# Moving the light-row ELU and its mask from VectorE to ScalarE and TensorE, with the sum formed in PSUM

A Trainium2 kernel in raw Bass, reviewed for correctness before it was run.

## The reference

~~~python
import numpy as np
import jax
import jax.numpy as jnp
def _softmax(x, axis=-1):
    return jax.nn.softmax(x, axis=axis)
def _gelu(x):
    return jax.nn.gelu(x, approximate=True)
def _silu(x):
    return jax.nn.silu(x)
def _sigmoid(x):
    return jax.nn.sigmoid(x)
def _layernorm(x, axis=-1, eps=1e-05):
    m = jnp.mean(x, axis=axis, keepdims=True)
    v = jnp.var(x, axis=axis, keepdims=True)
    return (x - m) / jnp.sqrt(v + eps)
def _scatter_add(tgt, idx, src, axis=0):
    return tgt.at[idx].add(src)
def _segment_sum(src, seg, n):
    return jax.ops.segment_sum(src, seg, n)
kernel_name = 'mk_adj_preln_d2_adj_r2_489404'
def setup_inputs(seed: int=0):
    np.random.seed(seed)
    _w = jnp.asarray
    def _rec_inputs():
        import jax
        import jax.numpy as jnp
        _gk = jax.random.key(seed)
        x = -0.0002928 + 1 * jax.random.normal(jax.random.fold_in(_gk, 1), (8192, 256), jnp.float32)
        _a = jax.random.bernoulli(jax.random.fold_in(_gk, 2), 0.000244141, (8192, 8192))
        adj = _a.astype(jnp.int32)
        return (x, adj)
    x, adj = _rec_inputs()
    def _L0_gnn_setup():
        import jax, jax.numpy as jnp
        import numpy as np
        N = 4096
        D_IN = 256
        D_OUT = 256
        key = jax.random.key(seed)
        k1, k2, k3, k4 = jax.random.split(key, 4)
        node_feats = jax.random.normal(k1, (N, D_IN), dtype=jnp.float32)
        adj_matrix = jax.random.randint(k2, (N, N), 0, 2, dtype=jnp.int32)
        w_self = jax.random.normal(k3, (D_OUT, D_IN), dtype=jnp.float32) * D_IN ** (-0.5)
        w_neigh = jax.random.normal(k4, (D_OUT, D_IN), dtype=jnp.float32) * D_IN ** (-0.5)
        return {'node_feats': node_feats, 'adj_matrix': adj_matrix, 'w_self': w_self, 'w_neigh': w_neigh}
    _L0_gnn_all = _L0_gnn_setup()
    _L0_gnn_in = {k: v for k, v in _L0_gnn_all.items() if k in ('w_self', 'w_neigh')}
    del _L0_gnn_all
    def _L1_gnn_setup():
        import jax, jax.numpy as jnp
        import numpy as np
        NEG_SLOPE = 0.2
        N, IN_DIM, OUT_DIM, N_HEADS = (2048, 256, 256, 4)
        D_K = OUT_DIM // N_HEADS
        key = jax.random.key(seed)
        k1, k2, k3, k4, k5 = jax.random.split(key, 5)
        H = jax.random.normal(k1, (N, IN_DIM), dtype=jnp.float32)
        A = jax.random.randint(k2, (N, N), 0, 2, dtype=jnp.int32)
        W = jax.random.normal(k3, (IN_DIM, OUT_DIM), dtype=jnp.float32) * (1.0 / np.sqrt(IN_DIM))
        a_l = jax.random.normal(k4, (N_HEADS, D_K), dtype=jnp.float32) * 0.1
        a_r = jax.random.normal(k5, (N_HEADS, D_K), dtype=jnp.float32) * 0.1
        return {'H': H, 'A': A, 'W': W, 'a_l': a_l, 'a_r': a_r}
    _L1_gnn_all = _L1_gnn_setup()
    _L1_gnn_in = {k: v for k, v in _L1_gnn_all.items() if k in ('W', 'a_l', 'a_r')}
    del _L1_gnn_all
    return {'x': x, 'adj': adj, 'L0_gnn_w_self': _L0_gnn_in['w_self'], 'L0_gnn_w_neigh': _L0_gnn_in['w_neigh'], 'L1_gnn_W': _L1_gnn_in['W'], 'L1_gnn_a_l': _L1_gnn_in['a_l'], 'L1_gnn_a_r': _L1_gnn_in['a_r']}
def reference(x, adj, L0_gnn_w_self, L0_gnn_w_neigh, L1_gnn_W, L1_gnn_a_l, L1_gnn_a_r):
    import jax
    import jax.numpy as jnp
    def _L0_gnn_ref(node_feats, adj_matrix, w_self, w_neigh):
        import jax, jax.numpy as jnp
        import numpy as np
        N = 4096
        D_IN = 256
        D_OUT = 256
        adj_f = adj_matrix.astype(node_feats.dtype)
        s = adj_f @ node_feats[:, 0]
        has_neigh = jnp.sum(adj_matrix, axis=1) > 0
        s = jnp.where(has_neigh, s, jnp.zeros_like(s))
        neigh_term = s[:, None] * jnp.sum(w_neigh, axis=1)[None, :]
        return jax.nn.relu(node_feats @ w_self.T + neigh_term)
    def _L1_gnn_ref(H, A, W, a_l, a_r):
        import jax, jax.numpy as jnp
        import numpy as np
        NEG_SLOPE = 0.2
        N, IN_DIM, OUT_DIM, N_HEADS = (2048, 256, 256, 4)
        D_K = OUT_DIM // N_HEADS
        n = H.shape[0]
        mask = A + jnp.eye(n, dtype=A.dtype) > 0
        Wh = (H @ W).reshape(n, N_HEADS, D_K)
        sl = jnp.einsum('nhd,hd->nh', Wh, a_l)
        sr = jnp.einsum('nhd,hd->nh', Wh, a_r)
        e = jax.nn.leaky_relu(sl[:, :, None] + sr.T[None, :, :], negative_slope=NEG_SLOPE)
        e = jnp.where(mask[:, None, :], e, -jnp.inf)
        alpha = jnp.nan_to_num(jax.nn.softmax(e, axis=2), nan=0.0)
        out = jnp.einsum('nhm,mhd->nhd', alpha, Wh).reshape(n, OUT_DIM)
        return jax.nn.elu(out)
    h = jnp.maximum(_layernorm(x, axis=-1), 0.0)
    x = x + _L0_gnn_ref(h, adj, L0_gnn_w_self, L0_gnn_w_neigh)
    h = jnp.maximum(_layernorm(x, axis=-1), 0.0)
    x = x + _L1_gnn_ref(h, adj, L1_gnn_W, L1_gnn_a_l, L1_gnn_a_r)
    return x
_drawn_inputs = setup_inputs
def setup_inputs(seed=0):
    import zlib
    import numpy as np
    out = dict(_drawn_inputs(seed))
    spreads = {}
    factors = {'L1_gnn_a_l': 32.675}
    for name, (base, spread) in spreads.items():
        noise = np.random.default_rng([zlib.crc32(name.encode()), seed]).standard_normal(out[name].shape)
        drawn = base * np.exp(spread * noise) if base else spread * noise
        out[name] = jnp.asarray(drawn.astype(out[name].dtype))
    for name, factor in factors.items():
        out[name] = (out[name] * factor).astype(out[name].dtype)
    return out
~~~

## The kernel before

This version passed the check below.

Parts that the change does not touch are left out, as marked.

~~~python
from contextlib import ExitStack
import concourse.bass as bass
from concourse import mybir
import numpy as np
F32 = mybir.dt.float32
I32 = mybir.dt.int32
U32 = mybir.dt.uint32
ALU = mybir.AluOpType
ACT = mybir.ActivationFunctionType
AX = mybir.AxisListType
P = 128
EPS = 1e-5
SLOPE = 0.2
RING = 3
RING2 = 4
PEELED = 3
SENT = 8
SLOTS = 16
ALWAYS = 6
CAND = SLOTS + 1
LIGHT = 4
ABSENT = 65536.0
FAR = 1e30
def preln_gnn_gat_kernel(nc, x, adj, w_self, w_neigh, w_gat, a_l, a_r, out):
    N, D = x.shape
    HEADS, DK = a_l.shape
    TILES = N // P
    HALF = N // 2
    DC = D // P
    ROW = D + 2 * HEADS
    SR, SL = D, D + HEADS
    XCH = 8
    assert D == 2 * P and HEADS * DK == D
    SORT, UPD, SCORE, MIX = 4, 2, 4, 4
    KEY0 = HALF - 0.5
    OVF, SORTED = 7, 23
    KEYS = SORTED + SLOTS
    PACKED = LIGHT + 1
    EMPTY = KEY0 + 0.5 - N
    h0_dram = nc.dram_tensor("h0_table", [N, 1], F32, kind="Internal").ap()
    keys_dram = nc.dram_tensor("keys_table", [N, SLOTS], F32, kind="Internal").ap()
    row_dram = nc.dram_tensor("row_table", [N, ROW], F32, kind="Internal").ap()
    x_tiles = x.rearrange("(t p) d -> p t d", p=P)
    with ExitStack() as ctx:
        def sb(name, shape, dt=F32):
            return ctx.enter_context(nc.sbuf_tensor(name, shape, dt))
        def ps(name):
            return ctx.enter_context(nc.psum_tensor(name, [P, 512], F32))
        def sem(name):
            return ctx.enter_context(nc.semaphore(name))
# ... lines 51 to 53 left out
        A = [big[:, s * (HALF + SENT):(s + 1) * (HALF + SENT)] for s in range(2 * RING)]
# ... lines 55 to 61 left out
        G = [of_big(PACKED, ROW) for _ in range(RING2)]
# ... lines 63 to 66 left out
        X = sb("x_rows", [P, TILES, D])
# ... lines 68 to 108 left out
        hT = ring("hT", [P, D])
        y = ring("low", [P, D])
        g = ring("g", [P, D])
        gT = ring("gT", [P, D])
        st1 = ring("st1_", [P, 6])
        mv1 = ring("mv1_", [P, 2])
        sd1 = ring("sd1_", [P, 1])
        rs1 = ring("rs1_", [P, 1])
        nm1 = ring("nm1_", [P, 1])
        rows = ring("rows", [P, ROW])
        nbr_last = sb("nbr_last", [P, SLOTS], U32)
        sc = ring("scores", [P, PACKED, HEADS], depth=RING2)
        sc2 = ring("leaky", [P, PACKED, HEADS], depth=RING2)
        mx = ring("mx", [P, HEADS], depth=RING2)
        pr = ring("probs", [P, PACKED, HEADS], depth=RING2)
        den = ring("den", [P, HEADS], depth=RING2)
        rden = ring("rden", [P, HEADS], depth=RING2)
        light = sb("light", [P, TILES])
        heavy_id = [sb(f"heavy_id{q}", [P, 1], U32) for q in range(2)]
        heavy_lists = [sb(f"heavy_lists{q}", [P, SLOTS], U32) for q in range(2)]
        heavy_pairs = sb("heavy_pairs", [1, 1], I32)
        most_due = sb("most_due", [1, 1], I32)
        p_u = [ps(f"p_u{i}") for i in range(RING)]
        p_hT, p_gT, p_row, p_cnt = ps("p_hT"), ps("p_gT"), ps("p_row"), ps("p_cnt")
        x_in = [sem(f"x_in{i}") for i in range(TILES // XCH)]
        w_in = sem("w_in")
        adj_in = [sem(f"adj_in{i}") for i in range(2 * RING)]
        sentinels = sem("sentinels")
        consts = sem("consts")
        pool_consts = sem("pool_consts")
        stat0_done, ln0_step, sd0_done, h0_done = sem("stat0_done"), sem("ln0_step"), sem("sd0_done"), sem("h0_done")
        h0_turned, h0_copied, h0_out = sem("h0_turned"), sem("h0_copied"), sem("h0_out")
        w_turned, w_copied, wa_step = sem("w_turned"), sem("w_copied"), sem("wa_step")
        vs_done, vs_copied = sem("vs_done"), sem("vs_copied")
# ... lines 143 to 159 left out
        def steps(depth):
            rounds = TILES // depth
            def num(k, r):
                return k * depth + r
            def later_round(k):
                return not isinstance(k, int) or k > 0
            def run(eng, *stages):
                def step(k, r):
                    for stage, lag in stages:
# ... lines 169 to 182 left out
        def ask_filled(pool, ask, tile_due, j=ALWAYS):
            if j < SLOTS:
                with pool.If(tile_due > 16 * j):
                    ask(j)
                    ask_filled(pool, ask, tile_due, j + 1)
        def x_tile(k, r):
            return X[:, bass.ds(num(k, r), 1), :].rearrange("p a d -> p (a d)")
        with nc.Block() as block:
# ... lines 191 to 210 left out
            def _(pool):
                nc.gpsimd.memset(ident[:], 0.0).then_inc(pool_consts, 1)
                nc.gpsimd.iota(rown[:], [[-P, TILES]], base=0, channel_multiplier=-1,
                               allow_small_or_imprecise_dtypes=True).then_inc(pool_consts, 1)
                nc.gpsimd.iota(mcol[:], [[1, P]], base=0, channel_multiplier=0,
                               allow_small_or_imprecise_dtypes=True).then_inc(pool_consts, 1)
                pool.wait_ge(pool_consts, 3)
                nc.gpsimd.affine_select(out=ident[:], in_=ident[:], compare_op=ALU.not_equal, fill=1.0,
# ... lines 219 to 221 left out
                def gather(k, r):
# ... lines 223 to 232 left out
                    def ask(j):
                        nc.gpsimd.indirect_dma_start(
                            out=h0g[r][:, j:j + 1], out_offset=None, in_=h0_dram[:, :],
                            in_offset=bass.IndirectOffsetOnAxis(ap=nbr[r][:, j:j + 1], axis=0),
                            bounds_check=N - 1, oob_is_err=False).then_inc(h0_in[r], 16)
                    for j in range(ALWAYS):
                        ask(j)
# ... lines 240 to 243 left out
            def _(dve):
# ... lines 245 to 271 left out
                ln(nc.vector.tensor_tensor(h0c[:], h0c[:], nmr0[:], ALU.add), 6)
                nc.vector.tensor_scalar(h0c[:], h0c[:], 0.0, None, ALU.max).then_inc(h0_done, 1)
                dve.wait_ge(w_in, 16 * 5)
                dve.wait_ge(consts, 1)
# ... lines 276 to 329 left out
            def _(act):
# ... lines 331 to 335 left out
                for i, dst in enumerate((wselfT[:], wneighT)):
                    act.wait_ge(w_turned, i + 1)
                    nc.scalar.copy(dst.rearrange("p c d -> p (c d)"), p_u[i][:]).then_inc(w_copied, 1)
                act.wait_ge(vs_done, 1)
                nc.scalar.copy(vsum[:], p_u[2][:, 0:D]).then_inc(vs_copied, 1)
                act.wait_ge(ln0_step, 3)
                nc.scalar.activation(tmp0[:], tmp0[:], ACT.Sqrt, bias=eps[:], scale=1.0 / D).then_inc(sd0_done, 1)
                act.wait_ge(h0_turned, 1)
                nc.scalar.copy(h0r[:], p_cnt[0:TILES, 0:P]).then_inc(h0_copied, 1)
# ... lines 345 to 359 left out
                def list_neighbours(k, r):
# ... lines 361 to 364 left out
                    sorted_keys = keys[r][:, SORTED:KEYS]
                    nc.scalar.activation(nbr[r][:], sorted_keys, ACT.Copy, bias=KEY0, scale=-1.0).then_inc(nbr_ready, 1)
                    nc.scalar.copy(keys_all[:, bass.ds(t, 1), :].rearrange("p a j -> p (a j)"), sorted_keys
                                   ).then_inc(keys_kept, 1)
                def keep_counts(k, r):
# ... lines 370 to 376 left out
                    nc.scalar.activation(more[0:1, bass.ds(t, 1)], degree[0:1, bass.ds(t, 1)], ACT.Relu,
                                         bias=due_bias[0:1, :], scale=16.0).then_inc(more_ready, 1)
                    act.wait_ge(more_ready, t + 1)
                    nc.scalar.activation(due[0:1, bass.ds(t, 1)], more[0:1, bass.ds(t, 1)], ACT.Copy, bias=16.0 * ALWAYS
                                         ).then_inc(due_ready, 1)
                def first_norm(k, r):
# ... lines 383 to 385 left out
                    nc.scalar.activation(h[r][:], x_tile(k, r), ACT.Relu, bias=nmr0[:, bass.ds(t, 1)],
                                         scale=rstd0[:, bass.ds(t, 1)]).then_inc(h_ready, 1)
                    act.wait_ge(h_turned, t + 1)
                    if later_round(k):
                        act.wait_ge(u_ready, t - RING + 1)
                    nc.scalar.copy(hT[r][:], p_hT[:, 0:D]).then_inc(hT_ready, 1)
                def sum_neighbours(k, r):
                    t = num(k, r)
# ... lines 394 to 397 left out
                    act.wait_ge(s_summed, t + 1)
                    nc.scalar.activation(sdiag[r][:], ident[:], ACT.Copy, scale=svec[r][:]).then_inc(sdiag_ready, 1)
                def deviation(k, r):
                    act.wait_ge(mv_ready, num(k, r) + 1)
                    nc.scalar.activation(sd1[r][:], mv1[r][:, 1:2], ACT.Sqrt, bias=eps[:]).then_inc(sd_ready, 1)
                def second_norm(k, r):
                    t = num(k, r)
# ... lines 405 to 426 left out
            def _(pe):
# ... lines 428 to 440 left out
                pe.wait_ge(h0_done, 1)
                nc.tensor.transpose(p_cnt[0:TILES, 0:P], h0c[:], ident[:]).then_inc(h0_turned, 1)
                pe.wait_ge(h0_copied, 1)
                pe.wait_ge(vs_copied, 1)
                pe.wait_ge(wa_step, 4 * DC)
                def count(k, r):
                    t = num(k, r)
                    pe.wait_ge(valid_ready, t + 1)
                    if not (isinstance(t, int) and t == 0):
                        pe.wait_ge(due_ready, t)
                    nc.tensor.matmul(p_cnt[:, 0:KEYS], ones[:], valid[r][:], start=True, stop=True).then_inc(counted, 1)
                def turn_first(k, r):
                    t = num(k, r)
# ... lines 454 to 459 left out
                def first_product(k, r):
# ... lines 461 to 467 left out
                    pe.wait_ge(sdiag_ready, t + 1)
                    nc.tensor.matmul(p_u[r][:, 0:D], sdiag[r][:], vsum[:], start=False, stop=True).then_inc(u_ready, 1)
                def table_rows(k, r):
                    t = num(k, r)
# ... lines 472 to 490 left out
        D_STEPS = 7
# ... lines 492 to 502 left out
        with nc.Block() as block:
# ... lines 504 to 553 left out
            def _(act):
                def norms(i, t):
                    wait_alone(act, d_in, (i + 1) * 16 * 5)
                    nc.scalar.activation(h[0][:], x_at(t), ACT.Relu, bias=nmr0[:, bass.ds(t, 1)],
                                         scale=rstd0[:, bass.ds(t, 1)]).then_inc(d_h, 1)
                    act.wait_ge(d_hT, i + 1)
                    nc.scalar.copy(hT[0][:], p_hT[:, 0:D]).then_inc(d_hT_copied, 1)
                    act.wait_ge(d_stats, i + 1)
                    nc.scalar.activation(sd1[0][:], mv1[0][:, 1:2], ACT.Sqrt, bias=eps[:]).then_inc(d_sd, 1)
                    wait_alone(act, d_norm, i + 1)
                    nc.scalar.activation(g[0][:], x_at(t), ACT.Relu, bias=nm1[0][:], scale=rs1[0][:]).then_inc(d_g, 1)
                    act.wait_ge(d_gT, i + 1)
                    nc.scalar.copy(gT[0][:], p_gT[:, 0:D]).then_inc(d_gT_copied, 1)
# ... lines 567 to 574 left out
            def _(pe):
                def products(i, t):
                    pe.wait_ge(d_h, i + 1)
                    for c in range(DC):
                        last = nc.tensor.transpose(p_hT[:, c * P:(c + 1) * P], h[0][:, c * P:(c + 1) * P], ident[:])
                    last.then_inc(d_hT, 1)
                    pe.wait_ge(d_hT_copied, i + 1)
                    for c in range(DC):
                        last = nc.tensor.matmul(p_u[0][:, 0:D], hT[0][:, c * P:(c + 1) * P], wselfT[:, c, :],
                                                start=(c == 0), stop=(c == DC - 1))
                    last.then_inc(d_u, 1)
                    pe.wait_ge(d_g, i + 1)
                    for c in range(DC):
                        last = nc.tensor.transpose(p_gT[:, c * P:(c + 1) * P], g[0][:, c * P:(c + 1) * P], ident[:])
                    last.then_inc(d_gT, 1)
                    pe.wait_ge(d_gT_copied, i + 1)
                    for c in range(DC):
                        last = nc.tensor.matmul(p_row[:, 0:ROW], gT[0][:, c * P:(c + 1) * P], wx[:, c, :],
                                                start=(c == 0), stop=(c == DC - 1))
                    last.then_inc(d_row, 1)
                each_dense_tile(pe, products)
        table_step, pack_step, masked = sem("table_step"), sem("pack_step"), sem("masked")
        tiles_counted, counts_copied, ranked, packed = sem("tiles_counted"), sem("counts_copied"), sem("ranked"), sem("packed")
        spread, pack_ready, keys_out = sem("spread"), sem("pack_ready"), sem("keys_out")
        lists_ready, self_in = sem("lists_ready"), [sem(f"self_in{i}") for i in range(RING2)]
        rows_in = [sem(f"rows_in{i}") for i in range(RING2)]
        score_step, shifted, exp_done = sem("score_step"), sem("shifted"), sem("exp_done")
        mix_step, mixed, mixed_exp, low_ready = sem("mix_step"), sem("mixed"), sem("mixed_exp"), sem("low_ready")
        res_step, res_ready = sem("res_step"), sem("res_ready")
        res_out = [sem(f"res_out{i}") for i in range(RING2)]
        lists, mixv, low, res = nbr + [nbr_last], h + hT[0:1], y + hT[1:2], g + hT[2:3]
        num, later_round, run = steps(RING2)
        w_keys_in, w_rows_in, w_x_in, w_out = ([sem(f"{n}{q}") for q in range(2)]
                                               for n in ("w_keys_in", "w_rows_in", "w_x_in", "w_out"))
        tri_step, w_lists_ready, w_step = (sem(n) for n in ("tri_step", "w_lists_ready", "w_step"))
        w_ids_free, w_ids_ready = sem("w_ids_free"), sem("w_ids_ready")
        w_shifted, w_exp_done, w_mixed, w_mixed_exp, w_low_ready, w_res_ready = (
            sem(f"w_{n}") for n in ("shifted", "exp_done", "mixed", "mixed_exp", "low_ready", "res_ready"))
        HEAVY_STEPS = 11
        ROUND = 1.5 * 2 ** 23
        before, heavy, after, place, block_no, place_in, id_key = (of_big(TILES) for _ in range(7))
        idf = of_big(TILES + 2)
        penalty = of_big(TILES, PACKED)
        gone = of_big(TILES, LIGHT)
# ... lines 619 to 622 left out
        HG = [of_big(CAND, ROW) for _ in range(2)]
# ... lines 624 to 636 left out
                with eng.Fori(0, count) as i:
                    body(i)
        with nc.Block() as block:
            @block.sync
            def _(sp):
                sp.dma_start(keys_dram.rearrange("(t p) j -> p t j", p=P), keys_all[:]).then_inc(keys_out, 16)
                def own_rows(k, r):
                    t = num(k, r)
                    if later_round(k):
                        sp.wait_ge(mixed, t - RING2 + 1)
                    sp.dma_start(G[r][:, 0, :], row_dram[bass.ds(t * P, P), :]).then_inc(self_in[r], 16)
                def write(k, r):
                    t = num(k, r)
                    sp.wait_ge(res_ready, t + 1)
                    sp.dma_start(out[bass.ds(t * P, P), :], res[r][:]).then_inc(res_out[r], 16)
                run(sp, (own_rows, 0), (write, 4))
                sp.wait_ge(keys_out, 16)
                for r in range(RING2):
                    sp.wait_ge(res_out[r], 16 * len(range(r, TILES, RING2)))
            @block.gpsimd
            def _(pool):
                nc.gpsimd.memset(earlier, 1.0).then_inc(tri_step, 1)
                pool.wait_ge(tri_step, 1)
                nc.gpsimd.affine_select(out=earlier, in_=earlier, compare_op=ALU.is_gt, fill=0.0,
                                        base=0, pattern=[[1, P]], channel_multiplier=-1).then_inc(tri_step, 1)
                def gather(k, r):
                    t = num(k, r)
                    wait_alone(pool, lists_ready, t + 1)
                    if later_round(k):
                        wait_alone(pool, mixed, t - RING2 + 1)
                    for j in range(LIGHT):
                        nc.gpsimd.indirect_dma_start(
                            out=G[r][:, j + 1, :], out_offset=None, in_=row_dram[:, :],
                            in_offset=bass.IndirectOffsetOnAxis(ap=lists[r][:, j:j + 1], axis=0),
                            bounds_check=N - 1, oob_is_err=False).then_inc(rows_in[r], 16)
                run(pool, (gather, 0))
                pool.wait_ge(keys_out, 16)
                def from_table(table, dst, ids, signal):
                    nc.gpsimd.indirect_dma_start(
                        out=dst, out_offset=None, in_=table[:, :], in_offset=bass.IndirectOffsetOnAxis(ap=ids, axis=0),
                        bounds_check=N - 1, oob_is_err=False).then_inc(signal, 16)
                def heavy_pair(i):
                    wait_alone(pool, w_ids_ready, i * 2 + 2)
# ... lines 680 to 693 left out
                    for r in range(RING2):
                        pool.wait_ge(res_out[r], 16 * len(range(r, TILES, RING2)))
                    for q in range(2):
                        from_table(out, w_x[q], heavy_id[q][:], w_x_in[q])
                    for q in range(2):
                        wait_alone(pool, w_res_ready, i * 2 + q + 1)
                        nc.gpsimd.indirect_dma_start(
                            out=out[:, :], out_offset=bass.IndirectOffsetOnAxis(ap=heavy_id[q][:], axis=0), in_=w_res[q],
                            in_offset=None, bounds_check=N - 1, oob_is_err=False).then_inc(w_out[q], 16)
                    for q in range(2):
                        wait_alone(pool, w_out[q], (i + 1) * 16)
                    pool.sem_inc(w_ids_free, 1)
                each_heavy_pair(pool, heavy_pair)
            @block.tensor
            def _(pe):
                pe.wait_ge(pack_step, 1)
                nc.tensor.matmul(p_hT[0:TILES, 0:P], heavy, ones[:], start=True, stop=True).then_inc(tiles_counted, 1)
                pe.wait_ge(tri_step, 2)
                nc.tensor.matmul(p_gT[:, 0:TILES], earlier, heavy, start=True, stop=False)
                pe.wait_ge(counts_copied, 1)
                nc.tensor.matmul(p_gT[:, 0:TILES], tiles_before[0:TILES, :], earlier[0:TILES, 0:TILES],
                                 start=False, stop=True).then_inc(ranked, 1)
                nc.tensor.matmul(p_cnt[:, 0:TILES], ones[:], heavy, start=True, stop=True).then_inc(ranked, 1)
                pe.wait_ge(spread, 1)
                for t in range(TILES):
                    last = nc.tensor.matmul(p_row[:, 0:TILES], hot_place[:, t, :], hot_block[:, t, :],
                                            start=(t == 0), stop=(t == TILES - 1))
                last.then_inc(packed, 1)
            @block.scalar
            def _(act):
                act.wait_ge(tiles_counted, 1)
                nc.scalar.copy(tiles_before[0:TILES, :], p_hT[0:TILES, 0:P]).then_inc(counts_copied, 1)
                def list_rows(k, r):
                    t = num(k, r)
                    if later_round(k):
                        act.wait_ge(mixed, t - RING2 + 1)
                    nc.scalar.activation(lists[r][:], keys_all[:, bass.ds(t, 1), :].rearrange("p a j -> p (a j)"),
                                         ACT.Copy, bias=KEY0, scale=-1.0).then_inc(lists_ready, 1)
                def exps(k, r):
                    act.wait_ge(shifted, num(k, r) + 1)
                    nc.scalar.activation(pr[r][:], sc[r][:], ACT.Exp).then_inc(exp_done, 1)
                def elu_low(k, r):
                    t = num(k, r)
                    act.wait_ge(mixed, t + 1)
                    if later_round(k):
                        act.wait_ge(res_ready, t - RING2 + 1)
                    nc.scalar.activation(low[r][:], mixv[r][:], ACT.Exp).then_inc(mixed_exp, 1)
                    act.wait_ge(mixed_exp, t + 1)
                    nc.scalar.activation(low[r][:], low[r][:], ACT.Relu, bias=1.0, scale=-1.0).then_inc(low_ready, 1)
                def first_ids(k, r):
                    if isinstance(k, int) and num(k, r) == PEELED * RING2 - 1:
                        act.wait_ge(pack_ready, 2)
                        for q in range(2):
                            nc.scalar.activation(heavy_id[q][:], idf[:, q:q + 1], ACT.Copy).then_inc(w_ids_ready, 1)
                run(act, (list_rows, 0), (exps, 2), (elu_low, 3), (first_ids, 0))
                def heavy_pair(i):
                    for q in range(2):
                        wait_alone(act, w_shifted, i * 2 + q + 1)
                        nc.scalar.activation(w_pr[q], w_sc[q], ACT.Exp).then_inc(w_exp_done, 1)
                        wait_alone(act, w_mixed, i * 2 + q + 1)
                        nc.scalar.activation(w_low[q], w_mix[q], ACT.Exp).then_inc(w_mixed_exp, 1)
                        wait_alone(act, w_mixed_exp, i * 2 + q + 1)
                        nc.scalar.activation(w_low[q], w_low[q], ACT.Relu, bias=1.0, scale=-1.0).then_inc(w_low_ready, 1)
                    wait_alone(act, w_ids_free, i + 1)
                    for q in range(2):
                        nc.scalar.activation(heavy_id[q][:], idf[:, bass.ds(i * 2 + 2 + q, 1)], ACT.Copy
                                             ).then_inc(w_ids_ready, 1)
                each_heavy_pair(act, heavy_pair)
            @block.vector
            def _(dve):
                def pack(ins, n):
                    ins.then_inc(pack_step, 1)
                    dve.wait_ge(pack_step, n)
                def per_tile(ap, n):
                    return ap.rearrange("p (t o) -> p t o", o=1).broadcast_to([P, TILES, n])
                def numbers(n):
                    return mcol[:, 0:n].rearrange("p (o m) -> p o m", o=1).broadcast_to([P, TILES, n])
                pack(nc.vector.tensor_scalar(heavy, keys_all[:, :, LIGHT], EMPTY, None, ALU.is_ge), 1)
                nc.vector.tensor_scalar(light[:], heavy, 0.5, None, ALU.is_lt)
                nc.vector.memset(penalty[:, :, 0], 0.0)
                nc.vector.tensor_scalar(gone, keys_all[:, :, 0:LIGHT], EMPTY, -FAR, ALU.is_lt, ALU.mult)
                nc.vector.tensor_tensor(penalty[:, :, 1:PACKED], keys_all[:, :, 0:LIGHT], per_tile(rown[:], LIGHT),
                                        ALU.is_equal).then_inc(table_step, 1)
                nc.vector.tensor_scalar(after, rown[:], -1.0, KEY0 + 1.0, ALU.mult, ALU.add)
                nc.vector.tensor_reduce(most_due[:], due[:], AX.X, ALU.max)
                dve.wait_ge(table_step, 1)
                nc.vector.scalar_tensor_tensor(penalty[:, :, 1:PACKED], penalty[:, :, 1:PACKED], -FAR, gone,
                                               ALU.mult, ALU.add).then_inc(table_step, 1)
                dve.wait_ge(ranked, 2)
                pack(nc.vector.scalar_tensor_tensor(place, light[:], 2.0 * N, p_gT[:, 0:TILES], ALU.mult, ALU.add), 2)
                nc.vector.tensor_reduce(before[:, 0:1], p_cnt[:, 0:TILES], AX.X, ALU.add)
                pack(nc.vector.tensor_scalar(block_no, place, 0.5 - P / 2, 1.0 / P, ALU.add, ALU.mult), 3)
                pack(nc.vector.tensor_scalar(block_no, block_no, ROUND, None, ALU.add), 4)
                pack(nc.vector.tensor_scalar(block_no, block_no, -ROUND, None, ALU.add), 5)
                pack(nc.vector.scalar_tensor_tensor(place_in, block_no, -float(P), place, ALU.mult, ALU.add), 6)
                pack(nc.vector.tensor_scalar(before[:, 0:1], before[:, 0:1], P - 0.5, 0.5 / P, ALU.add, ALU.mult), 7)
                pack(nc.vector.tensor_scalar(before[:, 0:1], before[:, 0:1], ROUND, None, ALU.add), 8)
                pack(nc.vector.tensor_scalar(before[:, 0:1], before[:, 0:1], -ROUND, None, ALU.add), 9)
                nc.vector.tensor_copy(heavy_pairs[:], before[0:1, 0:1]).then_inc(pack_ready, 1)
                pack(nc.vector.tensor_tensor(hot_block, numbers(TILES), per_tile(block_no, TILES), ALU.is_equal), 10)
# ... lines 794 to 809 left out
                def highest(k, r):
                    dve.wait_ge(score_step, num(k, r) * SCORE + 3)
                    nc.vector.tensor_reduce(mx[r][:], slots_first(sc2[r][:]), AX.X, ALU.max).then_inc(score_step, 1)
                def shift(k, r):
                    dve.wait_ge(score_step, num(k, r) * SCORE + 4)
                    nc.vector.tensor_tensor(sc[r][:], sc2[r][:], heads(mx[r][:], PACKED), ALU.subtract).then_inc(shifted, 1)
                def sum_exps(k, r):
                    dve.wait_ge(exp_done, num(k, r) + 1)
                    nc.vector.tensor_reduce(den[r][:], slots_first(pr[r][:]), AX.X, ALU.add).then_inc(mix_step, 1)
                def invert(k, r):
                    dve.wait_ge(mix_step, num(k, r) * MIX + 1)
                    nc.vector.reciprocal(rden[r][:], den[r][:]).then_inc(mix_step, 1)
                def weights(k, r):
                    dve.wait_ge(mix_step, num(k, r) * MIX + 2)
                    nc.vector.tensor_tensor(pr[r][:], pr[r][:], heads(rden[r][:], PACKED), ALU.mult).then_inc(mix_step, 1)
                def weighted(rows_ap, probs, n):
                    by_head = rows_ap[:, 0:n, 0:D].rearrange("p j (h k) -> p j h k", h=HEADS)
                    w = probs[:, 0:n, :].rearrange("p j (h o) -> p j h o", o=1).broadcast_to([P, n, HEADS, DK])
                    return nc.vector.tensor_tensor(by_head, by_head, w, ALU.mult)
                def total(dst, rows_ap, n):
                    return nc.vector.tensor_reduce(dst, rows_ap[:, 0:n, 0:D].rearrange("p j d -> p d j"), AX.X, ALU.add)
                def weigh(k, r):
                    dve.wait_ge(mix_step, num(k, r) * MIX + 3)
                    weighted(G[r], pr[r][:], PACKED).then_inc(mix_step, 1)
                def mix(k, r):
                    dve.wait_ge(mix_step, num(k, r) * MIX + 4)
                    total(mixv[r][:], G[r], PACKED).then_inc(mixed, 1)
                def elu(k, r):
                    if later_round(k):
                        dve.wait_ge(res_out[r], k * 16)
                    dve.wait_ge(low_ready, num(k, r) + 1)
                    nc.vector.scalar_tensor_tensor(res[r][:], mixv[r][:], 0.0, low[r][:], ALU.max, ALU.subtract
                                                   ).then_inc(res_step, 1)
                def add_x(k, r):
                    t = num(k, r)
                    wait_alone(dve, res_step, t + 1)
                    nc.vector.scalar_tensor_tensor(res[r][:], res[r][:], light[:, bass.ds(t, 1)], x_tile(k, r),
                                                   ALU.mult, ALU.add).then_inc(res_ready, 1)
                def name_packed(k, r):
                    if not isinstance(k, int) or num(k, r) != 2 * RING2:
                        return
                    dve.wait_ge(packed, 1)
                    nc.vector.memset(idf[:, TILES:TILES + 2], float(N))
                    pack(nc.vector.tensor_scalar(idf[:, 0:TILES], p_row[:, 0:TILES], 0.5, float(N + 1), ALU.is_lt, ALU.mult), 11)
                    pack(nc.vector.scalar_tensor_tensor(idf[:, 0:TILES], idf[:, 0:TILES], -1.0, p_row[:, 0:TILES], ALU.add, ALU.add), 12)
                    nc.vector.tensor_scalar(id_key, idf[:, 0:TILES], -1.0, KEY0, ALU.mult, ALU.add)
                    for q in range(2):
                        nc.vector.memset(w_x[q], 0.0)
                        nc.vector.memset(w_keys[q], 0.0)
                        nc.vector.memset(w_penalty[q], 0.0)
                        last = nc.vector.memset(HG[q][:, 0, :], 0.0)
                    last.then_inc(pack_ready, 1)
                dve.wait_ge(table_step, 2)
                run(dve, (score, 0), (sum_exps, 1), (mask, 0), (invert, 1), (leaky, 0), (weights, 1), (highest, 0),
                    (weigh, 1), (shift, 0), (elu, 2), (mix, 1), (add_x, 2), (name_packed, 0))
                due_total = dve.alloc_register("heavy_due_total")
                dve.reg_mov(due_total, 0)
                def heavy_pair(i):
                    most = dve.value_load(most_due[0:1, 0:1], min_val=16 * ALWAYS, max_val=16 * SLOTS)
                    dve.reg_add(due_total, due_total, most)
                    dve.reg_add(due_total, due_total, 16)
                    for q in range(2):
                        heavy_tile(i, q, most)
                def heavy_tile(i, q, most):
                    def step(ins, n):
                        ins.then_inc(w_step, 1)
                        wait_alone(dve, w_step, (i * 2 + q) * HEAVY_STEPS + n)
                    wait_alone(dve, w_keys_in[q], (i + 1) * 16)
                    nc.vector.tensor_scalar(w_gone[q], w_keys[q], EMPTY, -FAR, ALU.is_lt, ALU.mult)
                    step(nc.vector.tensor_scalar(w_penalty[q][:, 1:CAND], w_keys[q], id_key[:, bass.ds(i * 2 + q, 1)], -FAR,
# ... lines 880 to 884 left out
                    step(nc.vector.tensor_tensor(w_sc[q], w_sc[q], w_penalty[q].rearrange("p (j o) -> p j o", o=1)
                                                 .broadcast_to([P, CAND, HEADS]), ALU.add), 4)
                    step(nc.vector.scalar_tensor_tensor(w_sc2[q], w_sc[q], SLOPE, w_sc[q], ALU.mult, ALU.max), 5)
                    step(nc.vector.tensor_reduce(w_mx[q], slots_first(w_sc2[q]), AX.X, ALU.max), 6)
                    nc.vector.tensor_tensor(w_sc[q], w_sc2[q], heads(w_mx[q], CAND), ALU.subtract).then_inc(w_shifted, 1)
                    wait_alone(dve, w_exp_done, i * 2 + q + 1)
                    step(nc.vector.tensor_reduce(w_den[q], slots_first(w_pr[q]), AX.X, ALU.add), 7)
# ... lines 892 to 913 left out
        BLOCKS = HALF // P
        E_STEPS, E_TILE_STEPS = 12, 7
# ... lines 916 to 933 left out
        with nc.Block() as block:
            @block.sync
            def _(sp):
                def load(i, t):
# ... lines 938 to 945 left out
                    sp.wait_ge(e_res, i + 1)
                    sp.dma_start(out[bass.ds(t * P, P), :], res[0][:]).then_inc(e_out, 16)
                    sp.wait_ge(e_out, (i + 1) * 16)
                    sp.sem_inc(e_free, 1)
                each_dense_tile(sp, load)
            @block.vector
            def _(dve):
                dve.sem_inc(e_free, 1)
                dve.sem_inc(e_block_free, 1)
                def attend(i, t):
# ... lines 956 to 964 left out
                    def one_block(n, s, b):
# ... lines 966 to 990 left out
                        wait_alone(dve, e_product, n + 1)
                        nc.vector.tensor_tensor(e_acc, e_acc, p_u[2][:, 0:D], ALU.add).then_inc(e_block_free, 1)
                        wait_alone(dve, e_block_free, n + 2)
                        dve.sem_inc(e_step, 1)
                    each_block(dve, i, one_block)
                    tile_step(nc.vector.reciprocal(e_sum, e_l), 3)
                    tile_step(nc.vector.tensor_tensor(per_head(e_acc), per_head(e_acc), over_columns(e_sum, DK), ALU.mult), 4)
                    nc.vector.tensor_scalar(e_lowv, e_acc, 0.0, None, ALU.min).then_inc(e_low, 1)
                    tile_step(nc.vector.scalar_tensor_tensor(res[0][:], e_acc, 0.0, x_at(t), ALU.max, ALU.add), 5)
                    wait_alone(dve, e_low_exp, i + 1)
# ... lines 1001 to 1005 left out
            def _(act):
                def exps(i, t):
                    def one_block(n, s, b):
                        act.wait_ge(e_args, n + 1)
                        nc.scalar.activation(e_corr, e_dc, ACT.Exp)
                        nc.scalar.activation(e_p, e_sc, ACT.Exp).then_inc(e_exps, 1)
                        act.wait_ge(e_turned, n + 1)
                        nc.scalar.copy(e_pT, p_u[1][:]).then_inc(e_copied, 1)
                    each_block(act, i, one_block)
                    act.wait_ge(e_low, i + 1)
# ... lines 1016 to 1018 left out
            def _(pe):
                def products(i, t):
                    def one_block(n, s, b):
                        pe.wait_ge(e_diag, n + 1)
                        nc.tensor.matmul(p_u[0][:], ones[:], e_dg, start=True, stop=True).then_inc(e_spread, 1)
                        pe.wait_ge(e_exps, n + 1)
                        for q in range(HEADS):
# ... lines 1026 to 1034 left out
_INS = ["x", "adj", "L0_gnn_w_self", "L0_gnn_w_neigh", "L1_gnn_W", "L1_gnn_a_l", "L1_gnn_a_r"]
def kernel(**inputs):
# ... lines 1037 to 1042 left out
    for name in _INS:
        a = _np.ascontiguousarray(inputs[name])
        arrays[f"in_{name}_dram"] = a
        args.append(nc.dram_tensor(f"in_{name}_dram", a.shape, _mybir.dt.from_np(a.dtype), kind="ExternalInput").ap())
    args.append(nc.dram_tensor("out_0_dram", inputs["x"].shape, _mybir.dt.float32, kind="ExternalOutput").ap())
# ... lines 1048 to 1051 left out
~~~

## The change

The change takes work off VectorE in the light-row attention loop. ScalarE now builds both halves of the ELU, already multiplied by the light-row mask: `relu(light*v)` and `relu(light - light*exp(v))`. TensorE subtracts the second from the first in PSUM with an identity and a negated identity. VectorE is left with a single add of the residual `x`, at a lag of three tiles, and the output write moves to a lag of five.

~~~diff
--- before.py
+++ after.py
@@ -123,8 +123,10 @@
         pr = ring("probs", [P, PACKED, HEADS], depth=RING2)
         den = ring("den", [P, HEADS], depth=RING2)
         rden = ring("rden", [P, HEADS], depth=RING2)
         light = sb("light", [P, TILES])
+        minus_light = sb("minus_light", [P, TILES])
+        minus_ident = sb("minus_ident", [P, P])
         heavy_id = [sb(f"heavy_id{q}", [P, 1], U32) for q in range(2)]
         heavy_lists = [sb(f"heavy_lists{q}", [P, SLOTS], U32) for q in range(2)]
         heavy_pairs = sb("heavy_pairs", [1, 1], I32)
         most_due = sb("most_due", [1, 1], I32)
@@ -598,10 +600,11 @@
         spread, pack_ready, keys_out = sem("spread"), sem("pack_ready"), sem("keys_out")
         lists_ready, self_in = sem("lists_ready"), [sem(f"self_in{i}") for i in range(RING2)]
         rows_in = [sem(f"rows_in{i}") for i in range(RING2)]
         score_step, shifted, exp_done = sem("score_step"), sem("shifted"), sem("exp_done")
-        mix_step, mixed, mixed_exp, low_ready = sem("mix_step"), sem("mixed"), sem("mixed_exp"), sem("low_ready")
-        res_step, res_ready = sem("res_step"), sem("res_ready")
+        mix_step, mixed, mixed_exp, parts_ready = sem("mix_step"), sem("mixed"), sem("mixed_exp"), sem("parts_ready")
+        signs_ready, elu_ready, res_ready = sem("signs_ready"), sem("elu_ready"), sem("res_ready")
+        p_elu = p_u + [p_hT]
         res_out = [sem(f"res_out{i}") for i in range(RING2)]
         lists, mixv, low, res = nbr + [nbr_last], h + hT[0:1], y + hT[1:2], g + hT[2:3]
         num, later_round, run = steps(RING2)
         w_keys_in, w_rows_in, w_x_in, w_out = ([sem(f"{n}{q}") for q in range(2)]
@@ -648,9 +651,9 @@
                 def write(k, r):
                     t = num(k, r)
                     sp.wait_ge(res_ready, t + 1)
                     sp.dma_start(out[bass.ds(t * P, P), :], res[r][:]).then_inc(res_out[r], 16)
-                run(sp, (own_rows, 0), (write, 4))
+                run(sp, (own_rows, 0), (write, 5))
                 sp.wait_ge(keys_out, 16)
                 for r in range(RING2):
                     sp.wait_ge(res_out[r], 16 * len(range(r, TILES, RING2)))
             @block.gpsimd
@@ -718,8 +721,17 @@
                 for t in range(TILES):
                     last = nc.tensor.matmul(p_row[:, 0:TILES], hot_place[:, t, :], hot_block[:, t, :],
                                             start=(t == 0), stop=(t == TILES - 1))
                 last.then_inc(packed, 1)
+                def add_parts(k, r):
+                    t = num(k, r)
+                    pe.wait_ge(parts_ready, t + 1)
+                    if later_round(k):
+                        pe.wait_ge(res_ready, t - RING2 + 1)
+                    nc.tensor.matmul(p_elu[r][:, 0:D], ident[:], mixv[r][:], start=True, stop=False)
+                    nc.tensor.matmul(p_elu[r][:, 0:D], minus_ident[:], low[r][:], start=False, stop=True
+                                     ).then_inc(elu_ready, 1)
+                run(pe, (add_parts, 0))
             @block.scalar
             def _(act):
                 act.wait_ge(tiles_counted, 1)
                 nc.scalar.copy(tiles_before[0:TILES, :], p_hT[0:TILES, 0:P]).then_inc(counts_copied, 1)
@@ -731,22 +743,26 @@
                                          ACT.Copy, bias=KEY0, scale=-1.0).then_inc(lists_ready, 1)
                 def exps(k, r):
                     act.wait_ge(shifted, num(k, r) + 1)
                     nc.scalar.activation(pr[r][:], sc[r][:], ACT.Exp).then_inc(exp_done, 1)
-                def elu_low(k, r):
-                    t = num(k, r)
-                    act.wait_ge(mixed, t + 1)
-                    if later_round(k):
-                        act.wait_ge(res_ready, t - RING2 + 1)
+                def elu_parts(k, r):
+                    t = num(k, r)
+                    wait_alone(act, mixed, t + 1)
+                    if later_round(k):
+                        wait_alone(act, res_ready, t - RING2 + 1)
                     nc.scalar.activation(low[r][:], mixv[r][:], ACT.Exp).then_inc(mixed_exp, 1)
-                    act.wait_ge(mixed_exp, t + 1)
-                    nc.scalar.activation(low[r][:], low[r][:], ACT.Relu, bias=1.0, scale=-1.0).then_inc(low_ready, 1)
+                    wait_alone(act, mixed_exp, t + 1)
+                    if isinstance(k, int) and num(k, r) == 0:
+                        act.wait_ge(signs_ready, 1)
+                    nc.scalar.activation(mixv[r][:], mixv[r][:], ACT.Relu, scale=light[:, bass.ds(t, 1)])
+                    nc.scalar.activation(low[r][:], low[r][:], ACT.Relu, bias=light[:, bass.ds(t, 1)],
+                                         scale=minus_light[:, bass.ds(t, 1)]).then_inc(parts_ready, 1)
                 def first_ids(k, r):
                     if isinstance(k, int) and num(k, r) == PEELED * RING2 - 1:
                         act.wait_ge(pack_ready, 2)
                         for q in range(2):
                             nc.scalar.activation(heavy_id[q][:], idf[:, q:q + 1], ACT.Copy).then_inc(w_ids_ready, 1)
-                run(act, (list_rows, 0), (exps, 2), (elu_low, 3), (first_ids, 0))
+                run(act, (list_rows, 0), (exps, 2), (elu_parts, 3), (first_ids, 0))
                 def heavy_pair(i):
                     for q in range(2):
                         wait_alone(act, w_shifted, i * 2 + q + 1)
                         nc.scalar.activation(w_pr[q], w_sc[q], ACT.Exp).then_inc(w_exp_done, 1)
@@ -769,8 +785,10 @@
                 def numbers(n):
                     return mcol[:, 0:n].rearrange("p (o m) -> p o m", o=1).broadcast_to([P, TILES, n])
                 pack(nc.vector.tensor_scalar(heavy, keys_all[:, :, LIGHT], EMPTY, None, ALU.is_ge), 1)
                 nc.vector.tensor_scalar(light[:], heavy, 0.5, None, ALU.is_lt)
+                nc.vector.tensor_scalar(minus_ident[:], ident[:], -1.0, None, ALU.mult)
+                nc.vector.tensor_scalar(minus_light[:], heavy, -1.0, None, ALU.add).then_inc(signs_ready, 1)
                 nc.vector.memset(penalty[:, :, 0], 0.0)
                 nc.vector.tensor_scalar(gone, keys_all[:, :, 0:LIGHT], EMPTY, -FAR, ALU.is_lt, ALU.mult)
                 nc.vector.tensor_tensor(penalty[:, :, 1:PACKED], keys_all[:, :, 0:LIGHT], per_tile(rown[:], LIGHT),
                                         ALU.is_equal).then_inc(table_step, 1)
@@ -833,19 +851,14 @@
                     weighted(G[r], pr[r][:], PACKED).then_inc(mix_step, 1)
                 def mix(k, r):
                     dve.wait_ge(mix_step, num(k, r) * MIX + 4)
                     total(mixv[r][:], G[r], PACKED).then_inc(mixed, 1)
-                def elu(k, r):
-                    if later_round(k):
-                        dve.wait_ge(res_out[r], k * 16)
-                    dve.wait_ge(low_ready, num(k, r) + 1)
-                    nc.vector.scalar_tensor_tensor(res[r][:], mixv[r][:], 0.0, low[r][:], ALU.max, ALU.subtract
-                                                   ).then_inc(res_step, 1)
                 def add_x(k, r):
                     t = num(k, r)
-                    wait_alone(dve, res_step, t + 1)
-                    nc.vector.scalar_tensor_tensor(res[r][:], res[r][:], light[:, bass.ds(t, 1)], x_tile(k, r),
-                                                   ALU.mult, ALU.add).then_inc(res_ready, 1)
+                    if later_round(k):
+                        wait_alone(dve, res_out[r], k * 16)
+                    wait_alone(dve, elu_ready, t + 1)
+                    nc.vector.tensor_tensor(res[r][:], p_elu[r][:, 0:D], x_tile(k, r), ALU.add).then_inc(res_ready, 1)
                 def name_packed(k, r):
                     if not isinstance(k, int) or num(k, r) != 2 * RING2:
                         return
                     dve.wait_ge(packed, 1)
@@ -860,9 +873,9 @@
                         last = nc.vector.memset(HG[q][:, 0, :], 0.0)
                     last.then_inc(pack_ready, 1)
                 dve.wait_ge(table_step, 2)
                 run(dve, (score, 0), (sum_exps, 1), (mask, 0), (invert, 1), (leaky, 0), (weights, 1), (highest, 0),
-                    (weigh, 1), (shift, 0), (elu, 2), (mix, 1), (add_x, 2), (name_packed, 0))
+                    (weigh, 1), (shift, 0), (add_x, 3), (mix, 1), (name_packed, 0))
                 due_total = dve.alloc_register("heavy_due_total")
                 dve.reg_mov(due_total, 0)
                 def heavy_pair(i):
                     most = dve.value_load(most_due[0:1, 0:1], min_val=16 * ALWAYS, max_val=16 * SLOTS)
~~~

## The check

The check is the build for the chip, then a run in the instruction-level simulator with its race detector on. The run must end, and the outputs must be finite and agree with the reference within bounds. The ways it can end:

A. it passes
B. a data race: two accesses to the same memory (SBUF, PSUM or DRAM) that nothing orders, a PSUM bank conflict among them
C. a semaphore race: a wait that different increments can meet, or an increment or clear that is not ordered with a wait and can change what the wait sees
D. deadlock or hang: instructions wait on each other for ever, whether the build finds the cycle, the simulator stops, or the run times out
E. NaN or inf turns up in an output or on the way
F. wrong values: finite, but they differ from the reference by more than the check allows
G. a read of memory that was never written or still holds another tile's data, or an access out of bounds
H. the build refuses the kernel: no space, an operand or instruction that the hardware rules do not allow, or a check of the builder such as low-precision accumulation
I. the chip stops the program with an error

## The review, before the run

**Algebra.** `heavy` is 0 or 1, so `light` is 1-heavy and `minus_light` is heavy-1, which equals -light. A light row gets relu(v) - relu(1-exp(v)), the ELU. A heavy row gets 0 - 0 + x, as before.

**Spread of a non-finite value.** An identity matmul would carry an inf or NaN from one row to every row of its column, which the elementwise form did not do. `low*(-0)` would be NaN if exp overflowed on a heavy row. `mixv` is a convex average of `Wh` entries of order 1, so exp stays far below overflow. Absent slots already had to be finite, because 0*NaN would have reached the old output too.

**PSUM banks.** `p_elu = p_u + [p_hT]` gives four banks for r in 0..3.
- `p_hT` is written at the top of this block for `tiles_counted`. ScalarE copies it, and TensorE passes `pe.wait_ge(counts_copied, 1)` before any `add_parts`.
- No shown code in this block uses `p_u` otherwise, and earlier uses lie behind a block boundary.
- Reuse of a bank waits for `res_ready >= t-3`, meaning the VectorE read of tile t-4 has finished.
- Each group is `start=True`, then `start=False, stop=True`, over the same 256 columns. This follows the Trainium skill's PSUM page, where the first matmul clears the written bits and the next adds.
- `add_x` has one PSUM and one SBUF input, which is allowed.

**`mixv[r]`.** VectorE `mix(t)` runs in step t+1, after `add_x(t-2)`, which waited for `elu_ready >= t-1`. TensorE has therefore finished reading tile t-4, and ScalarE's in-place Relu came before that read. Within ScalarE, the Relu follows `wait_alone(act, mixed_exp, t + 1)`, so exp has finished reading.

**`low[r]`.** The new exp waits for `res_ready >= t-3`, which implies TensorE finished tile t-4. The second activation reads `low` after the `mixed_exp` wait.

**Signal only on the later instruction.** `parts_ready` sits on the second of two activations, and `signs_ready` on the last of three VectorE writes. The passing code relies on the same in-order completion with `e_corr` and `e_p`.

**Constants.** ScalarE waits for `signs_ready` at tile 0 before reading `light`. TensorE's read of `minus_ident` is ordered through `parts_ready`.

**`res[r]`.** `add_x` waits for `res_out[r] >= 16k`. The next write cannot be issued until that `add_x` signals, so one DMA at most is in flight per semaphore.

**Counts.** `mixed_exp`, `parts_ready`, `elu_ready` and `res_ready` each rise once per tile from one engine, 64 in all. `mix_step` still rises four times per tile.

**Deadlock.**
- VectorE step s needs `exp_done` of tile s-1 from ScalarE step s+1, which needs `shifted` from VectorE step s-1.
- `add_x(s-3)` needs ScalarE step s, whose latest need is `mixed` of tile s-3 from VectorE step s-2.
- The write of tile t-4 happens in SP step t+1. It needs `res_ready` from VectorE step t-1, while `add_x(t)` comes in step t+3.
- TensorE enters its loop after `packed`, which depends on `spread`, set up before the VectorE loop.

There is no cycle.

**Operand forms.** The Relu with dynamic `bias` and `scale` columns has the form of `first_norm`. The matmuls have the fp32 form of the `sdiag` product, with N=256.

**Least trusted place.** This is `(write, 5)` together with the hidden body of `run`. Lag 5 exceeds the depth of 4. If the drain ran only four extra steps, tile 63 would never be written and SP would hang on `res_out`. The same helper serves the depth-3 loop, where 64 tiles leave a remainder, so its drain must already be more general than one round. With `PEELED = 3`, the first looped step reaches tile 12-5 = 7, round 1, so indices stay non-negative.

**Space.** The two new tensors add 256 + 512 bytes per partition. `X` takes 64 KiB and `big` about 96 KiB. The rest looks like roughly 40 KiB, which is close to the 208 KiB that the skill's SBUF page gives as usable, but inside it. One semaphore more is harmless.

Chances: A 83%, B 4%, C 1%, D 4%, E 1%, F 2%, G 1%, H 4%, I 0%.

Forecast: A.

## The result

The version passed the check.

## Why

The riskiest places are buffers whose writers and readers moved to other engines. Each is closed by a wait.

**`mixv[r]`.** `mix` names no reader of the old contents. For tile t it runs in VectorE step t+1, after `add_x` of tile t-2 in that step, because the list reads `(add_x, 3), (mix, 1)`. That `add_x` has passed `wait_alone(dve, elu_ready, t + 1)` with its own tile number, so `elu_ready` is at least t-1. TensorE has then finished with tile t-4, the previous user of the buffer. With `add_x` at lag 5 the guarantee would just reach t-4. At lag 6 it would stop at t-5, and `mix` could overwrite a matmul operand still being read.

**In-place ScalarE work.** `wait_alone(act, mixed_exp, t + 1)` stands before both Relus. The first overwrites what the Exp read, and the second reads what the Exp wrote. Without the wait, nothing named would hold the second read behind the Exp's write.

**One signal for two writes.** `parts_ready` sits on the second Relu and covers the first by in-order completion on ScalarE. A signal on the first only would leave TensorE's read of `low[r]` unordered.

**PSUM.** `p_elu = p_u + [p_hT]` gives four distinct banks. TensorE's `pe.wait_ge(res_ready, t - RING2 + 1)` holds tile t until VectorE has read tile t-4, so a write and a read of one bank do not overlap. `p_hT` was used earlier in the block, but TensorE passes `pe.wait_ge(counts_copied, 1)` first. Only one group is open per bank. On the chip, `start=True` on the second matmul would have left only the negated term.

**`res[r]`.** `wait_alone(dve, res_out[r], k * 16)` requires all k earlier writes of that slot to have landed. The next write cannot start before the new `res_ready`, so no two DMAs share the semaphore in flight.

**Progress.** VectorE step s needs ScalarE step s for `add_x`. That ScalarE step needs at latest `shifted` of tile s-2 and `mixed` of tile s-3, both from VectorE step s-2. With `add_x` at lag 1 in its present position, VectorE would wait for a result that needs the `mix` later in the same step, and the loop would hang. SP at write lag 5 needs VectorE step s-2 before it goes on to the rows for step s+1, so it stays ahead.

**New gate.** TensorE starts `add_parts` only after the packing matmuls. The first `add_x`, in VectorE step 3, therefore depends on `spread`, where earlier the loop first needed `packed` in step 8. The run ended, so `spread` does not depend on a later step.

**Values.** A light row has `light` = 1 and `minus_light` = -1, giving relu(v) - relu(1 - exp(v)). A heavy row has both at 0 and leaves x, which the heavy pass later gathers from `out`. Dropping the mask would have added a wrong ELU to those rows.

The evidence does not settle what `wait_alone` does beyond a wait, how `run` drains its lags, or where `spread` is raised. The slips named above are not run.

## On a chip

The Trainium skill's PSUM page says that two engines on one bank and quadrant at once raise an error and can corrupt data. The `res_ready` and `elu_ready` waits in the code are what keep TensorE and VectorE apart, and no chip run is shown. Whether the fp32 identity products round on the chip as in the simulator, and whether the step gets faster, rests on nothing shown.

## The review in hindsight

The forecast was right. The deciding step was tracing reuse of `mixv[r]` through a wait that belongs to a different function: `mix(t)` comes after `add_x(t-2)`, "which waited for `elu_ready >= t-1`". That closed the one overwrite among the moved buffers whose own stage does not wait for the old reader. The bank reuse, the `res[r]` write-out and the lag arithmetic were likewise tied to lines with correct numbers.

Two supports were thinner than they sounded. The review said `packed` depends on `spread`, "set up before the VectorE loop", but no printed line raises `spread`; of the two operands of the packing product, only `hot_block` is seen to be computed before the loop. This mattered, because the change moved the loop's first dependence on that chain from step 8 to step 3. The review also rested the shared `parts_ready` signal on `e_corr` and `e_p`, where the reader of `e_corr` is not printed. The unsignalled write of `gone`, covered by `table_step` in the same block, is a precedent visible in full, though its writer and its reader are both VectorE.

## What to carry to other kernels

When a stage moves to another engine, go through every buffer it read and find which wait now protects the next overwrite; the wait may sit in another stage and hold only through lag and order. Compute that margin against the ring depth. When an engine gets a new loop behind its one-time setup, check that no other engine's early step now needs that loop while the setup needs a later step. For an elementwise step turned into PSUM accumulation, check that each bank has one open group, that the first matmul starts it, and that its reader has finished before the next start.
